# A change to a kernel

A Trainium2 kernel in Tile for eight cores. Each change is traced through the code before it is run; then its result is given, and at the end why.

## The inputs

From the reference program:

~~~python
kernel_name = 'mk_xattn_ffn_d2_seqx_r4_952b55'
~~~

The reference program's inputs, by name, type and shape, before any split over the cores:

~~~text
x: bfloat16 [8, 256, 256]
ctx_1024: bfloat16 [8, 256, 256]
L0_ffn_w_gate: bfloat16 [768, 256]
L0_ffn_w_up: bfloat16 [768, 256]
L0_ffn_w_down: bfloat16 [256, 768]
L1_xattn_Wq: bfloat16 [256, 256]
L1_xattn_bq: bfloat16 [256]
L1_xattn_Wk: bfloat16 [256, 256]
L1_xattn_bk: bfloat16 [256]
L1_xattn_Wv: bfloat16 [256, 256]
L1_xattn_bv: bfloat16 [256]
L1_xattn_Wo: bfloat16 [256, 256]
L1_xattn_bo: bfloat16 [256]
L1_ffn_W1: bfloat16 [8, 256, 512]
L1_ffn_b1: bfloat16 [8, 512]
L1_ffn_W2: bfloat16 [8, 512, 256]
L1_ffn_b2: bfloat16 [8, 256]
L1_ffn_Wr: bfloat16 [256, 8]
L1_ffn_br: bfloat16 [8]
~~~

## The kernel

This version passes the check below. Parts that the changes do not touch are left out, as marked.

~~~python
from concourse import mybir
import numpy as np
import ml_dtypes
BF = mybir.dt.bfloat16
F = mybir.dt.float32
I16 = mybir.dt.int16
I32 = mybir.dt.int32
U16 = mybir.dt.uint16
ALU = mybir.AluOpType
AX = mybir.AxisListType
ACT = mybir.ActivationFunctionType
CORES = ("core_a", "core_b", "hbm")
QMAX = 32767.0
NEG = -1.0e30
BOUND2 = 57600.0
def input_shard_spec():
    return {
        "x": (CORES, None, None),
        "ctx_1024": (CORES, None, None),
        "L0_ffn_w_gate": (CORES, None),
        "L0_ffn_w_up": (CORES, None),
        "L0_ffn_w_down": (CORES, None),
    }
def _mask():
# ... lines 25 to 29 left out
    return np.tile(m, (4, 8)).astype(ml_dtypes.bfloat16)
def _consts(nc):
    ident = nc.inline_tensor(np.eye(128, dtype=np.float32).astype(ml_dtypes.bfloat16), name="c_ident")
    identf = nc.inline_tensor(np.eye(128, dtype=np.float32), name="c_identf")
    mask = nc.inline_tensor(_mask(), name="c_mask")
    sel = np.zeros((2, 2, 128), np.float32)
    sel[0, 0] = 1
    sel[1, 1] = 1
    sel = nc.inline_tensor(sel, name="c_sel")
    blk = nc.inline_tensor(np.repeat(np.eye(4, dtype=np.float32), 32, axis=0).astype(ml_dtypes.bfloat16), name="c_blk")
    desc = nc.inline_tensor(np.tile(np.arange(8, 0, -1, dtype=np.float32), (128, 2)), name="c_desc")
    return ident, identf, mask, sel, desc, blk
def kernel(tc, ins, outs):
    nc = tc.nc
    out = outs[0]
    mm = nc.tensor.matmul
    V = nc.vector
    A = nc.scalar
    P = nc.gpsimd
    x, ctx = ins["x"], ins["ctx_1024"]
    c_ident, c_identf, c_mask, c_sel, c_desc, c_blk = _consts(nc)
    E = mybir.EngineType
    with (
        tc.manual_schedule(engines={E.PE, E.DVE, E.Activation, E.Pool}),
        tc.sbuf_pool(name="sb", bufs=1) as sp,
        tc.sbuf_pool(name="rot", bufs=3) as rp,
        tc.psum_pool(name="ps2", bufs=2) as pp2,
        tc.psum_pool(name="ps1", bufs=4) as pp1,
    ):
        def sb(shape, dt, name):
            return sp.tile(shape, dt, name=name)
        def ps2(dt=F):
            return pp2.tile([128, 2, 512 if dt is F else 1024], dt, name="w2b", tag="w2b")
        def ps1(dt=F):
            return pp1.tile([128, 512 if dt is F else 1024], dt, name="w1b", tag="w1b")
# ... lines 65 to 70 left out
        identf = sb([128, 128], F, "identf")
        sel = sb([2, 2, 128], F, "sel")
        desc = sb([128, 2, 8], F, "desc")
        blk = sb([128, 4], BF, "blk")
# ... lines 75 to 78 left out
        wr = sb([128, 2, 8], BF, "wr")
        br = sb([1, 8], BF, "br")
        b1 = sb([32, 128], BF, "b1")
        b2 = sb([8, 256], BF, "b2")
        w1 = sb([128, 8, 2, 512], BF, "w1")
        w2 = sb([128, 8, 4, 256], BF, "w2")
        ones = sb([128, 512], BF, "ones")
        mhalf = sb([128, 2, 1], F, "mhalf")
        xn0 = sb([128, 2, 272], BF, "xn0")
        wqT = sb([128, 2, 2, 16, 32], BF, "wqT")
        V1 = sb([128, 2, 16, 17], BF, "V1")
        gst = sb([2, 4], F, "gst")
        P.memset(ct[:, :, 256:272], 0.0)
        P.memset(xn0[:, :, 256:272], 0.0)
        P.memset(mhalf[:], -0.5)
        V.memset(vA[:, :, :, 16:32], 1.0)
# ... lines 95 to 98 left out
        V.memset(gst[:], 0.0)
        def load(eng, dst, src):
            eng.dma_start(out=dst, in_=src)
        S = nc.sync
# ... lines 103 to 109 left out
        for i in range(4):
            base = (i % 2) * 128 + (i // 2) * 64
            load(S, vA[:, :, i, 0:16], ctx[0, base : base + 64, :].rearrange("(g s) (h d) -> (s h) g d", s=8, d=16))
        for n, nm in enumerate(("Wq", "Wk", "Wv", "Wo")):
            load(S, wx[:, n], ins["L1_xattn_" + nm].rearrange("(t p) c -> p t c", p=128))
        def load1(e):
            load(S, w1[:, e : e + 2].rearrange("p e k f -> p (e k) f"), ins["L1_ffn_W1"][e : e + 2].rearrange("e (k p) f -> p (e k) f", p=128))
        def load2(eng, e):
            load(eng, w2[:, e : e + 2].rearrange("p e k f -> p (e k) f"), ins["L1_ffn_W2"][e : e + 2].rearrange("e (k p) f -> p (e k) f", p=128))
        load1(0)
        load(S, identf[:], c_identf[:])
        load(S, sel[:], c_sel[:])
        load(S, blk[:], c_blk[:])
        load1(2)
        for n, nm in enumerate(("bq", "bk")):
            load(S, bst[:, n], ins["L1_xattn_" + nm].rearrange("(o c) -> o c", o=1))
        for n, nm in enumerate(("bv", "bo")):
            load(S, bvo[:, n], ins["L1_xattn_" + nm].rearrange("(o c) -> o c", o=1))
        load1(4)
        load(S, desc[:].rearrange("p a b -> p (a b)"), c_desc[:])
        load(S, wr[:], ins["L1_ffn_Wr"].rearrange("(k p) e -> p k e", p=128))
        load(S, br[:], ins["L1_ffn_br"].rearrange("(o c) -> o c", o=1))
        load1(6)
        load(S, b1[:], ins["L1_ffn_b1"].rearrange("e (k f) -> (e k) f", f=128))
        load(S, b2[:], ins["L1_ffn_b2"][:, :])
        load2(S, 0)
        gu_all = sb([128, 4, 8, 96], BF, "gu_all")
        dn_all = sb([128, 6, 8, 32], BF, "dn_all")
        evs = [sb([2, 8, 1], F, f"ev{r}") for r in range(4)]
        every = [sb([128, 8, 256], BF, f"every{t}") for t in range(2)]
        with tc.collective(
            replica_groups=[list(range(8))],
            shared_outs=[gu_all[:], dn_all[:]] + [e[:] for e in every + evs],
            sems=8,
        ) as cc:
            def bcast(dst, src, sem, pat):
                cc.remote_dma_broadcast_einops(dst, src, remote_sem=cc.sems[sem], repeat=pat)
                cc.wait_inc(cc.sems[sem], 16, acquire=[dst])
            def warm(n):
                w = ps1()
                for _ in range(n):
                    mm(w[:, 0:256], lhsT=ident[:], rhs=ones[:, 0:256], start=True, stop=True)
            def stats(src, tag):
                st = sb([128, 2, 6], F, "st" + tag)
                mv = sb([128, 2, 2], F, "mv" + tag)
                rs = sb([128, 2, 1], F, "rs" + tag)
                for t in range(2):
                    V.bn_stats(st[:, t], src[:, t])
                for t in range(2):
                    V.bn_aggr(mv[:, t], st[:, t])
                V.tensor_scalar(rs[:], mv[:, :, 1:2], 1e-5, None, ALU.add)
                P.tensor_tensor(rs[:], rs[:], mhalf[:], ALU.pow)
                return mv, rs
            def head_transpose_k(src, dst):
                w = ps2()
                wv = w[:].rearrange("p b (h s) -> p (b h) s", s=64)
# ... lines 166 to 175 left out
            def head_transpose_q(src, dst):
                for b in range(2):
                    w = ps1()
                    wv = w[:].rearrange("p (h s) -> p h s", s=32)
                    for h in range(16):
                        for i in range(4):
                            base = 64 * (i // 2) + 32 * b
                            mm(
                                wv[32 * i : 32 * i + 32, h],
                                lhsT=src[:, i % 2, 16 * h : 16 * h + 32],
                                rhs=ident[:, base : base + 32],
                                start=True, stop=True, tile_position=(0, 32 * i),
                            )
                    (A.copy if b else V.tensor_copy)(dst[:, 32 * b : 32 * b + 32].rearrange("p s h -> p h s"), wv)
            def transpose_tok(src, w):
                for k in range(2):
                    for t in range(2):
                        nc.tensor.transpose(w[:, 256 * k + 128 * t : 256 * k + 128 * t + 128], src[:, t, 128 * k : 128 * k + 128], ident[:])
            def transpose_two(src, dst):
                for k in range(2):
                    w = ps1(BF)
# ... lines 197 to 203 left out
            qT = sb([128, 64, 16], BF, "qT")
# ... lines 205 to 212 left out
            wv3 = wraw[:].rearrange("p m (b k) -> p (m b) k", k=32)
            am = sb([96, 24], F, "am")
            V.tensor_reduce(am[:], wv3, AX.X, ALU.max, apply_absolute_value=True)
            ws = sb([96, 24], F, "ws")
            V.tensor_scalar(ws[:], am[:], 1.0 / 7.0, 1e-12, ALU.mult, ALU.max)
            wri = sb([96, 24], F, "wri")
            V.reciprocal(wri[:], ws[:])
            wq = sb([96, 24, 32], F, "wq")
            P.tensor_tensor(wq[:], wv3, wri[:].unsqueeze(2).to_broadcast([96, 24, 32]), ALU.mult)
            P.memset(wqT[:], 0.0)
            head_transpose_q(xn0, qT)
            PT = sb([128, 4, 8, 32], BF, "PT")
            nmx = sb([128, 4, 8], BF, "nmx")
            pe = sb([128, 4, 8, 32], BF, "pe")
# ... lines 227 to 305 left out
            x1 = sb([128, 2, 256], F, "x1")
# ... lines 307 to 323 left out
            wvoT = sb([128, 2, 2, 256], BF, "wvoT")
            b1T = sb([128, 32], F, "b1T")
            KT = sb([128, 4, 256], BF, "KT")
            bcol = sb([128, 2, 4], F, "bcol")
            bvT = sb([128, 2], BF, "bvT")
            bob = sb([128, 256], F, "bob")
            k2m = sb([4, 1], F, "k2m")
            def prep_w(n):
                w = ps1(BF)
                transpose_tok(wx[:, n], w)
                if n < 2:
                    A.copy(wqT[:, n, :, :, 0:16], w[:, 0:512].rearrange("p (k h d) -> p k h d", k=2, d=16))
                else:
                    A.copy(wvoT[:, n - 2], w[:, 0:512].rearrange("p (k c) -> p k c", k=2))
            def prep_bias():
                w = ps1()
                for n in range(2):
                    for hg in range(4):
                        mm(w[:, 4 * n + hg : 4 * n + hg + 1], lhsT=bqk[:, n, 4 * hg : 4 * hg + 4].rearrange("p h d -> p (h d)"), rhs=ones[0:1, 0:1], start=True, stop=True)
                for k in range(2):
                    mm(w[:, 8 + k : 9 + k], lhsT=bvo[0:1, 0, 128 * k : 128 * k + 128], rhs=ones[0:1, 0:1], start=True, stop=True)
                A.copy(bcol[:].rearrange("p n g -> p (n g)"), w[:, 0:8])
                A.copy(bvT[:], w[:, 8:10])
            def proj(dst_ps, n, src, hg):
                o = dst_ps[:, 256 * (hg % 2) : 256 * (hg % 2) + 256]
                for k in range(2):
                    mm(o, lhsT=wqT[:, n, k, 4 * hg : 4 * hg + 4].rearrange("p h d -> p (h d)"), rhs=src[:, k], start=(k == 0), stop=(k == 1))
                return o
            def prep_kv():
                for hp in range(2):
                    w = ps1()
                    o = [proj(w, 1, cT, hg) for hg in (2 * hp, 2 * hp + 1)]
                    for b in range(2):
                        hg = 2 * hp + b
                        A.activation(KT[:, hg], o[b], ACT.Identity, bias=bcol[:, 1, hg : hg + 1])
                w = ps1()
                for t in range(2):
                    for k in range(2):
                        mm(w[:, 256 * t : 256 * t + 256], lhsT=cT[:, k, 128 * t : 128 * t + 128], rhs=wvoT[:, 0, k], start=(k == 0), stop=(k == 1))
                A.copy(V1[:, :, :, 0:16], w[:].rearrange("p (t h d) -> p t h d", t=2, d=16))
            def prep_o():
                w = ps2(BF)
                nc.tensor.transpose(w[:, 0, 0:32], b1[:], ident[0:32, 0:32])
                A.copy(b1T[:], w[:, 0, 0:32])
                w = ps2()[:, 0]
                mm(w[:, 0:256], lhsT=ones[0:1, 0:128], rhs=bvo[:, 1], start=True, stop=False)
                for k in range(2):
                    mm(w[:, 0:256], lhsT=bvT[:, k : k + 1].to_broadcast([128, 128]), rhs=wvoT[:, 1, k], start=False, stop=(k == 1))
                A.copy(bob[:], w[:, 0:256])
            def norm2(src, dst, tag, pool=None):
                sq = sb([128, 4, 256], BF, "sq" + tag)
                V.tensor_tensor(sq[:], src[:], src[:], ALU.mult)
                part = sb([4, 2], F, "sp" + tag)
                for b in range(2):
                    w = ps1() if pool else ps2()[:, 0]
                    mm(w[0:4, 0:512], lhsT=blk[:], rhs=sq[:, 2 * b : 2 * b + 2].rearrange("p g s -> p (g s)"), start=True, stop=True)
                    V.tensor_reduce(part[:, b : b + 1], w[0:4, 0:512], AX.X, ALU.max)
                V.tensor_reduce(dst[:], part[:], AX.X, ALU.max)
            prep_bias()
            prep_w(1)
            prep_w(2)
            prep_w(0)
            prep_kv()
            def send_max(loc, n, r):
                tp = ps2()
                nc.tensor.transpose(tp[0:n, 0, 0:128], loc[:], identf[:])
                V.tensor_reduce(gst[0:n, r : r + 1], tp[0:n, 0, 0:128], AX.X, ALU.max)
                bcast(evs[r][:], gst[:, r : r + 1], 2 + r, "R p f -> S p R f")
            def recv_max(n, r, floor):
                gp = ps2()
                for f in range(n):
                    mm(gp[:, 0, 8 * f : 8 * f + 8], lhsT=sel[:, f], rhs=evs[r][:].rearrange("p r f -> p (r f)"), start=True, stop=True)
                u = sb([128, n], F, f"gu{r}")
                inv = sb([128, n], F, f"gi{r}")
                junk = sb([128, 8 * n], F, f"gj{r}")
                for f in reversed(range(n)):
                    V.tensor_scalar(junk[:, 8 * f : 8 * f + 8], gp[:, 0, 8 * f : 8 * f + 8], 1.0 / QMAX, floor, ALU.mult, ALU.max, accum_out=u[:, f : f + 1])
                V.reciprocal(inv[:], u[:])
                return u, inv
            def floor_over(s, tag):
                f = sb([128, 1], F, "fl" + tag)
                V.reciprocal(f[:], s)
                V.tensor_scalar(f[:], f[:], 1e-12, None, ALU.mult)
                return f[:]
# ... lines 408 to 417 left out
            xn1 = sb([128, 2, 256], F, "xn1")
            for t in range(2):
                V.tensor_scalar(xn1[:, t], yc[:, t], rs1[:, t], None, ALU.mult)
            xp = [ps1(), ps1()]
            for t in range(2):
                for k in range(2):
                    nc.tensor.transpose(xp[k][:, 128 * t : 128 * t + 128], xn1[:, t, 128 * k : 128 * k + 128], identf[:])
            prep_w(3)
            warm(3)
            s1, i1 = recv_max(1, 0, 1e-12)
            xi = sb([128, 2, 256], I16, "xi")
            xq = sb([128, 2, 256], BF, "xq")
            V.tensor_scalar(xi[:, 0], xp[0][:, 0:256], i1[:], None, ALU.mult)
            A.activation(xi[:, 1], xp[1][:, 0:256], ACT.Copy, scale=i1[:])
            for e in (2, 4, 6):
                load2(A, e)
            for k in range(2):
                V.tensor_copy(xq[:, k], xi[:, k])
            fl2 = floor_over(s1[:], "2")
            guv = gu_all[:].rearrange("p (m k) r i -> p m k (r i)", m=2)
            p01 = [[ps1(), ps1()] for _ in range(2)]
            p2 = ps2()
            def piece(m, p):
                return p01[p][m][:] if p < 2 else p2[:, m]
            lp = sb([128, 2, 3], F, "lp")
            for p in range(3):
                for m in range(2):
                    for c in (2 * p, 2 * p + 1):
                        for k in range(2):
                            mm(piece(m, p)[:, 256 * (c % 2) : 256 * (c % 2) + 256], lhsT=guv[:, m, k, 128 * c : 128 * c + 128], rhs=xq[:, k], start=(k == 0), stop=(k == 1))
                    if p < 2:
                        V.tensor_reduce(lp[:, m, p : p + 1], piece(m, p), AX.X, ALU.max, apply_absolute_value=True)
            for m in range(2):
                V.tensor_reduce(lp[:, m, 2:3], piece(m, 2), AX.X, ALU.max, apply_absolute_value=True)
            lg = sb([128, 2], F, "lg")
            V.tensor_reduce(lg[:], lp[:], AX.X, ALU.max)
            send_max(lg, 2, 1)
            prep_o()
            norm2(KT, k2m, "k")
            u2, i2 = recv_max(2, 1, fl2)
            nu = sb([128, 3, 512], I16, "nu")
            ng = sb([128, 3, 512], I16, "ng")
            th = sb([128, 3, 512], F, "th")
            nsg = sb([128, 3, 512], U16, "nsg")
            ff = sb([128, 3, 512], F, "ff")
            l3 = sb([128, 3], F, "l3")
            s2 = sb([128, 2], F, "s2")
            hsg = sb([128, 1], F, "hsg")
            V.tensor_scalar(hsg[:], u2[:, 1:2], s1[:], 0.5, ALU.mult, ALU.mult)
            for p in range(3):
                A.activation(ng[:, p], piece(1, p), ACT.Copy, scale=i2[:, 1:2])
                A.activation(th[:, p], ng[:, p], ACT.Tanh, scale=hsg[:])
                P.tensor_scalar(nsg[:, p], th[:, p], 32768.0, 32768.0, ALU.mult, ALU.add)
            V.tensor_scalar(nu[:, 0], piece(0, 0), i2[:, 0:1], None, ALU.mult)
            V.tensor_scalar(s2[:], u2[:], s1[:], None, ALU.mult)
            r3 = sb([128, 1], F, "r3")
            V.tensor_scalar(r3[:], s2[:, 1:2], 1.0 / 65536.0, None, ALU.mult)
            fl3 = floor_over(r3[:], "3")
            V.tensor_scalar(nu[:, 1], piece(0, 1), i2[:, 0:1], None, ALU.mult)
            for p in range(3):
                V.tensor_tensor(ff[:, p], ng[:, p], nsg[:, p], ALU.mult)
                V.tensor_reduce(l3[:, p : p + 1], ff[:, p], AX.X, ALU.max, apply_absolute_value=True)
            l3m = sb([128, 1], F, "l3m")
            V.tensor_reduce(l3m[:], l3[:], AX.X, ALU.max)
            send_max(l3m, 1, 2)
            V.tensor_scalar(nu[:, 2], piece(0, 2), i2[:, 0:1], None, ALU.mult)
            u3, i3 = recv_max(1, 2, fl3)
            nf = sb([128, 3, 512], I16, "nf")
            l4 = sb([128, 3], F, "l4")
            for p in range(3):
                if p == 1:
                    A.activation(nf[:, p], ff[:, p], ACT.Copy, scale=i3[:])
                else:
                    V.tensor_scalar(nf[:, p], ff[:, p], i3[:], None, ALU.mult)
                V.tensor_tensor(ff[:, p], nf[:, p], nu[:, p], ALU.mult)
                V.tensor_reduce(l4[:, p : p + 1], ff[:, p], AX.X, ALU.max, apply_absolute_value=True)
            l4m = sb([128, 1], F, "l4m")
            V.tensor_reduce(l4m[:], l4[:], AX.X, ALU.max)
            warm(24)
            send_max(l4m, 1, 3)
            r4 = sb([128, 1], F, "r4")
            V.scalar_tensor_tensor(r4[:], u3[:], r3[:], s2[:, 0:1], ALU.mult, ALU.mult)
            fl4 = floor_over(r4[:], "4")
            warm(3)
            u4, i4 = recv_max(1, 3, fl4)
            no = sb([128, 3, 512], I16, "no")
            nob = sb([128, 6, 256], BF, "nob")
            V.tensor_scalar(no[:, 0], ff[:, 0], i4[:], None, ALU.mult)
            A.activation(no[:, 1], ff[:, 1], ACT.Copy, scale=i4[:])
            V.tensor_copy(nob[:, 0:2], no[:, 0].rearrange("p (c s) -> p c s", c=2))
            V.tensor_scalar(no[:, 2], ff[:, 2], i4[:], None, ALU.mult)
            V.tensor_copy(nob[:, 2:4], no[:, 1].rearrange("p (c s) -> p c s", c=2))
            V.tensor_copy(nob[:, 4:6], no[:, 2].rearrange("p (c s) -> p c s", c=2))
            s4 = sb([128, 1], F, "s4")
            V.tensor_scalar(s4[:], u4[:], r4[:], None, ALU.mult)
            dp = ps2()
            for c in range(6):
                kk = (c % 2) * 3 + c // 2
                for t in range(2):
                    mm(dp[:, t, 0:256], lhsT=nob[:, c, 128 * t : 128 * t + 128], rhs=dn_all[:, kk].rearrange("p r o -> p (r o)"), start=(c == 0), stop=(c == 5))
            x2 = sb([128, 2, 256], F, "x2")
            for t in range(2):
                V.scalar_tensor_tensor(x2[:, t], dp[:, t, 0:256], s4[:], x1[:, t], ALU.mult, ALU.add)
            warm(16)
            xn2 = sb([128, 2, 256], BF, "xn2")
            mv2, rs2 = stats(x2[:], "2")
            x2b = sb([128, 2, 256], F, "x2b")
            for t in range(2):
# ... lines 526 to 530 left out
            Qa = sb([128, 4, 256], BF, "Qa")
            for hg in range(4):
# ... lines 533 to 535 left out
                else:
                    V.tensor_scalar(Qa[:, hg], o, bcol[:, 0, hg : hg + 1], None, ALU.add)
            On = sb([128, 2, 256], BF, "On")
            rcd = sb([128, 2, 16], F, "rcd")
            q2m = sb([4, 1], F, "q2m")
            flag = sb([1, 1], I32, "flag")
            nd = [ps1(), ps1()]
            ndv = [n_[:, 0:272].rearrange("p (t h d) -> p t h d", t=2, d=17) for n_ in nd]
            pxs = [sb([128, 2, 2, 256], BF, f"pexp{n}") for n in range(8)]
            def st(n):
                hg, hp = n // 2, n % 2
                s = ps2()
                for kt in range(2):
                    for h4 in (2 * hp, 2 * hp + 1):
                        mm(
                            s[:, h4 % 2, 256 * kt : 256 * kt + 256],
                            lhsT=KT[32 * h4 : 32 * h4 + 32, hg, 128 * kt : 128 * kt + 128],
                            rhs=Qa[32 * h4 : 32 * h4 + 32, hg, :],
                            start=True, stop=True, tile_position=(32 * h4, 0),
                        )
                px = pxs[n]
                A.activation(px[:].rearrange("p b k q -> p b (k q)"), s[:], ACT.Exp, scale=0.25)
            def pv(n):
                px = pxs[n]
                for b in range(2):
                    for qt in range(2):
                        for kt in range(2):
                            mm(
                                ndv[n // 4][:, qt, (2 * n + b) % 8], lhsT=px[:, b, kt, 128 * qt : 128 * qt + 128],
                                rhs=V1[:, kt, 2 * n + b], start=(kt == 0), stop=(kt == 1),
                            )
            def normalize(half):
                hs = slice(8 * half, 8 * half + 8)
                for t in range(2):
                    V.reciprocal(rcd[:, t, hs], ndv[half][:, t, :, 16])
                    V.tensor_tensor(
                        On[:, t, 128 * half : 128 * half + 128].rearrange("p (h d) -> p h d", d=16), ndv[half][:, t, :, 0:16],
                        rcd[:, t, hs].unsqueeze(2).to_broadcast([128, 8, 16]), ALU.mult,
                    )
            def run(lo, hi):
                st(lo)
                for n in range(lo, hi):
                    if n + 1 < hi:
                        st(n + 1)
                    pv(n)
            ngm = sb([128, 4, 2, 4, 32], BF, "ngm")
            def true_max():
                P.memset(ngm[:], 0.0)
                for hg in range(4):
                    for hp in range(2):
                        s = ps2()
                        for h4 in (2 * hp, 2 * hp + 1):
                            for qt in range(2):
                                mm(
                                    s[:, h4 % 2, 256 * qt : 256 * qt + 256],
                                    lhsT=Qa[32 * h4 : 32 * h4 + 16, hg, 128 * qt : 128 * qt + 128],
                                    rhs=KT[32 * h4 : 32 * h4 + 16, hg, :],
                                    start=True, stop=True, tile_position=(32 * h4, 0),
                                )
                        V.tensor_reduce(
                            ngm[:, hg, :, 2 * hp : 2 * hp + 2, 16].rearrange("p q h -> p h q"),
                            s[:].rearrange("p b (q k) -> p b q k", q=2), AX.X, ALU.max, negate=True,
                        )
                    mp = ps1()
                    for qt in range(2):
                        mm(mp[:, 128 * qt : 128 * qt + 128], lhsT=ngm[:, hg, qt].rearrange("p h d -> p (h d)"), rhs=ident[:], start=True, stop=True)
                    V.tensor_tensor(Qa[:, hg], mp[:, 0:256], Qa[:, hg], ALU.add)
            st(0)
            st(1)
            norm2(Qa, q2m, "q", ps1)
            pv(0)
            st(2)
            fp = ps1()
            mm(fp[0:1, 0:1], lhsT=q2m[:], rhs=k2m[:], start=True, stop=True)
            V.tensor_scalar(flag[:], fp[0:1, 0:1], BOUND2, None, ALU.is_gt)
            pv(1)
            st(3)
            pv(2)
            st(4)
            pv(3)
            normalize(0)
            st(5)
            pv(4)
            fv = nc.values_load(flag[0:1, 0:1], engines=[E.PE, E.DVE, E.Activation, E.Pool])
            with tc.If(fv != 0):
                true_max()
                run(0, 4)
                normalize(0)
# ... lines 624 to 630 left out
            pv(7)
            normalize(1)
            OT = sb([128, 2, 256], BF, "OT")
            op = ps2()
            for k in range(2):
                w = ps1(BF)
                for t in range(2):
                    nc.tensor.transpose(w[:, 128 * t : 128 * t + 128], On[:, t, 128 * k : 128 * k + 128], ident[:])
                A.copy(OT[:, k], w[:, 0:256])
            for k in range(2):
                for t in range(2):
                    mm(op[:, t, 0:256], lhsT=OT[:, k, 128 * t : 128 * t + 128], rhs=wvoT[:, 1, k], start=(k == 0), stop=(k == 1))
            x3 = sb([128, 2, 256], F, "x3")
            for t in range(2):
                V.tensor_tensor(x3[:, t], op[:, t, 0:256], x2b[:, t], ALU.add)
            warm(14)
            xn3 = sb([128, 2, 256], BF, "xn3")
            mv3, rs3 = stats(x3[:], "3")
            for t in range(2):
                V.tensor_scalar(xn3[:, t], x3[:, t], mv3[:, t, 0:1], rs3[:, t], ALU.subtract, ALU.mult)
# ... lines 651 to 655 left out
            mine = sb([128, 2, 256], BF, "mine")
            ohb = sb([128, 2, 8], BF, "ohb")
            ohT = sb([8, 256], BF, "ohT")
            def router():
                rlp = ps1()
                rl = rlp[:, 0:16].rearrange("p (t e) -> p t e", t=2)
                for t in range(2):
                    mm(rl[:, t], lhsT=ones[0:1, 0:128], rhs=br[:], start=True, stop=False)
                    for k in range(2):
                        mm(rl[:, t], lhsT=xT3[:, k, 128 * t : 128 * t + 128], rhs=wr[:, k], start=False, stop=(k == 1))
                return rl
# ... lines 667 to 685 left out
            def up(e, nv):
                hz = [ps1(), ps1()]
                for f in range(4):
                    for k in range(2):
                        mm(hz[f // 2][:, 256 * (f % 2) : 256 * (f % 2) + 256], lhsT=w1[:, e, k, 128 * f : 128 * f + 128], rhs=xT3[:, k], start=(k == 0), stop=(k == 1))
                for f in range(4):
                    hv = hz[f // 2][:, 256 * (f % 2) : 256 * (f % 2) + 256]
                    bias = b1T[:, 4 * e + f : 4 * e + f + 1]
                    if f < 2 or not nv:
                        A.activation(hTs[e][:, f], hv, ACT.Relu, bias=bias)
                    else:
                        V.tensor_scalar(hTs[e][:, f], hv, bias, 0.0, ALU.add, ALU.max)
            def down(e, t):
                y = ps2()[:, 0]
                for f in range(4):
                    mm(y[:, 0:256], lhsT=hTs[e][:, f, 128 * t : 128 * t + 128], rhs=w2[:, e, f], start=(f == 0), stop=(f == 3))
                V.scalar_tensor_tensor((mine if e == 7 else acc)[:, t], y[:, 0:256], oh[:, t, e : e + 1], (x3 if e == 0 else acc)[:, t], ALU.mult, ALU.add)
            def emit(t):
                bcast(every[t][:], mine[:, t], 6 + t, "R p f -> S p R f")
                nc.sync.dma_start(out=out[:, 128 * t : 128 * t + 128, :].rearrange("r p c -> p r c"), in_=every[t][:])
            rl = router()
            up(0, 0)
# ... lines 708 to 723 left out
~~~

## The check

Each version is built for the chip and then run in the instruction-level simulator with its race detector on. The run must end, and the outputs must be finite and agree with the reference within bounds. A version can fail by a data race, a semaphore race, a deadlock, NaN or inf, wrong values, a read of memory that it has not written, or a refusal by the build. The simulator fills memory that was never written with NaN and refuses most reads of bytes that still belong to an earlier tile. Tile gives a tile its slot at its first write; tiles of one tag take their slots in the order in which the code first writes them, while other ready work may be reordered; a deadlock over slots is found when the kernel is built. The race detector takes semaphore waits and drains, with what follows from them, as order. Queue order serves between TensorE's matmuls and transposes, except in the row-tile case below; on another engine it does not order a compute instruction's write after an earlier compute instruction's read, whatever the distance. It also counts as data races, when nothing orders them, two engines on one PSUM bank and 32-partition quadrant, reads included; two matmuls from different row tiles of one tiling mode into one bank and quadrant; and two Pool instructions in which different Q7 cores both read or both write the same 16 partitions, the cores being counted from each operand's start partition. A wait on an engine's compute instruction covers its earlier compute instructions. Most reads of SBUF or PSUM bytes last written under another tensor's name are refused, padding included.

## Change 1, to the kernel above

~~~diff
--- before.py
+++ after.py
@@ -12,6 +12,7 @@
 CORES = ("core_a", "core_b", "hbm")
 QMAX = 32767.0
 NEG = -1.0e30
+NEGF = 0.2786
 BOUND2 = 57600.0
 def input_shard_spec():
     return {
@@ -50,7 +51,7 @@
     c_ident, c_identf, c_mask, c_sel, c_desc, c_blk = _consts(nc)
     E = mybir.EngineType
     with (
-        tc.manual_schedule(engines={E.PE, E.DVE, E.Activation, E.Pool}),
+        tc.manual_schedule(engines={E.PE, E.DVE, E.Activation, E.Pool, E.SP}),
         tc.sbuf_pool(name="sb", bufs=1) as sp,
         tc.sbuf_pool(name="rot", bufs=3) as rp,
         tc.psum_pool(name="ps2", bufs=2) as pp2,
@@ -87,7 +88,7 @@
         xn0 = sb([128, 2, 272], BF, "xn0")
         wqT = sb([128, 2, 2, 16, 32], BF, "wqT")
         V1 = sb([128, 2, 16, 17], BF, "V1")
-        gst = sb([2, 4], F, "gst")
+        gst = sb([2, 6], F, "gst")
         P.memset(ct[:, :, 256:272], 0.0)
         P.memset(xn0[:, :, 256:272], 0.0)
         P.memset(mhalf[:], -0.5)
@@ -112,35 +113,41 @@
             load(S, vA[:, :, i, 0:16], ctx[0, base : base + 64, :].rearrange("(g s) (h d) -> (s h) g d", s=8, d=16))
         for n, nm in enumerate(("Wq", "Wk", "Wv", "Wo")):
             load(S, wx[:, n], ins["L1_xattn_" + nm].rearrange("(t p) c -> p t c", p=128))
-        def load1(e):
-            load(S, w1[:, e : e + 2].rearrange("p e k f -> p (e k) f"), ins["L1_ffn_W1"][e : e + 2].rearrange("e (k p) f -> p (e k) f", p=128))
-        def load2(eng, e):
-            load(eng, w2[:, e : e + 2].rearrange("p e k f -> p (e k) f"), ins["L1_ffn_W2"][e : e + 2].rearrange("e (k p) f -> p (e k) f", p=128))
-        load1(0)
+        def load1(e, k):
+            load(S, w1[:, e, k], ins["L1_ffn_W1"][e, 128 * k : 128 * k + 128, :])
+        def load2(e, k):
+            load(S, w2[:, e, 2 * k : 2 * k + 2], ins["L1_ffn_W2"][e, 256 * k : 256 * k + 256, :].rearrange("(k p) f -> p k f", p=128))
         load(S, identf[:], c_identf[:])
         load(S, sel[:], c_sel[:])
         load(S, blk[:], c_blk[:])
-        load1(2)
         for n, nm in enumerate(("bq", "bk")):
             load(S, bst[:, n], ins["L1_xattn_" + nm].rearrange("(o c) -> o c", o=1))
         for n, nm in enumerate(("bv", "bo")):
             load(S, bvo[:, n], ins["L1_xattn_" + nm].rearrange("(o c) -> o c", o=1))
-        load1(4)
-        load(S, desc[:].rearrange("p a b -> p (a b)"), c_desc[:])
-        load(S, wr[:], ins["L1_ffn_Wr"].rearrange("(k p) e -> p k e", p=128))
-        load(S, br[:], ins["L1_ffn_br"].rearrange("(o c) -> o c", o=1))
-        load1(6)
-        load(S, b1[:], ins["L1_ffn_b1"].rearrange("e (k f) -> (e k) f", f=128))
-        load(S, b2[:], ins["L1_ffn_b2"][:, :])
-        load2(S, 0)
+        for e in range(5):
+            for k in range(2):
+                load1(e, k)
+        def load_rest():
+            load(S, b1[:], ins["L1_ffn_b1"].rearrange("e (k f) -> (e k) f", f=128))
+            load(S, b2[:], ins["L1_ffn_b2"][:, :])
+            load(S, desc[:].rearrange("p a b -> p (a b)"), c_desc[:])
+            load(S, wr[:], ins["L1_ffn_Wr"].rearrange("(k p) e -> p k e", p=128))
+            load(S, br[:], ins["L1_ffn_br"].rearrange("(o c) -> o c", o=1))
+            for e in range(5, 8):
+                for k in range(2):
+                    load1(e, k)
+        def load_w2(lo, hi):
+            for e in range(lo, hi):
+                for k in range(2):
+                    load2(e, k)
         gu_all = sb([128, 4, 8, 96], BF, "gu_all")
         dn_all = sb([128, 6, 8, 32], BF, "dn_all")
-        evs = [sb([2, 8, 1], F, f"ev{r}") for r in range(4)]
+        evs = [sb([2, 8, 1], F, f"ev{r}") for r in range(6)]
         every = [sb([128, 8, 256], BF, f"every{t}") for t in range(2)]
         with tc.collective(
             replica_groups=[list(range(8))],
             shared_outs=[gu_all[:], dn_all[:]] + [e[:] for e in every + evs],
-            sems=8,
+            sems=10,
         ) as cc:
             def bcast(dst, src, sem, pat):
                 cc.remote_dma_broadcast_einops(dst, src, remote_sem=cc.sems[sem], repeat=pat)
@@ -186,7 +193,7 @@
                                 rhs=ident[:, base : base + 32],
                                 start=True, stop=True, tile_position=(0, 32 * i),
                             )
-                    (A.copy if b else V.tensor_copy)(dst[:, 32 * b : 32 * b + 32].rearrange("p s h -> p h s"), wv)
+                    (V.tensor_copy if b else A.copy)(dst[:, 32 * b : 32 * b + 32].rearrange("p s h -> p h s"), wv)
             def transpose_tok(src, w):
                 for k in range(2):
                     for t in range(2):
@@ -213,6 +220,7 @@
             wv3 = wraw[:].rearrange("p m (b k) -> p (m b) k", k=32)
             am = sb([96, 24], F, "am")
             V.tensor_reduce(am[:], wv3, AX.X, ALU.max, apply_absolute_value=True)
+            head_transpose_q(xn0, qT)
             ws = sb([96, 24], F, "ws")
             V.tensor_scalar(ws[:], am[:], 1.0 / 7.0, 1e-12, ALU.mult, ALU.max)
             wri = sb([96, 24], F, "wri")
@@ -220,7 +228,7 @@
             wq = sb([96, 24, 32], F, "wq")
             P.tensor_tensor(wq[:], wv3, wri[:].unsqueeze(2).to_broadcast([96, 24, 32]), ALU.mult)
             P.memset(wqT[:], 0.0)
-            head_transpose_q(xn0, qT)
+            fence = sb([128, 4], BF, "fence")
             PT = sb([128, 4, 8, 32], BF, "PT")
             nmx = sb([128, 4, 8], BF, "nmx")
             pe = sb([128, 4, 8, 32], BF, "pe")
@@ -327,7 +335,7 @@
             bcol = sb([128, 2, 4], F, "bcol")
             bvT = sb([128, 2], BF, "bvT")
             bob = sb([128, 256], F, "bob")
-            k2m = sb([4, 1], F, "k2m")
+            k2m = sb([1, 1], F, "k2m")
             def prep_w(n):
                 w = ps1(BF)
                 transpose_tok(wx[:, n], w)
@@ -356,6 +364,7 @@
                     for b in range(2):
                         hg = 2 * hp + b
                         A.activation(KT[:, hg], o[b], ACT.Identity, bias=bcol[:, 1, hg : hg + 1])
+            def prep_v():
                 w = ps1()
                 for t in range(2):
                     for k in range(2):
@@ -370,36 +379,45 @@
                 for k in range(2):
                     mm(w[:, 0:256], lhsT=bvT[:, k : k + 1].to_broadcast([128, 128]), rhs=wvoT[:, 1, k], start=False, stop=(k == 1))
                 A.copy(bob[:], w[:, 0:256])
-            def norm2(src, dst, tag, pool=None):
-                sq = sb([128, 4, 256], BF, "sq" + tag)
-                V.tensor_tensor(sq[:], src[:], src[:], ALU.mult)
-                part = sb([4, 2], F, "sp" + tag)
-                for b in range(2):
-                    w = ps1() if pool else ps2()[:, 0]
-                    mm(w[0:4, 0:512], lhsT=blk[:], rhs=sq[:, 2 * b : 2 * b + 2].rearrange("p g s -> p (g s)"), start=True, stop=True)
-                    V.tensor_reduce(part[:, b : b + 1], w[0:4, 0:512], AX.X, ALU.max)
-                V.tensor_reduce(dst[:], part[:], AX.X, ALU.max)
+            sqs = sb([128, 4, 256], BF, "sqs")
+            ncol = sb([128, 2], F, "ncol")
+            def square(src):
+                V.tensor_tensor(sqs[:], src[:], src[:], ALU.mult)
+            def norm_mm(n):
+                w = ps1()
+                for hg in range(4):
+                    for t in range(2):
+                        mm(w[:, 8 * hg + 4 * t : 8 * hg + 4 * t + 4], lhsT=sqs[:, hg, 128 * t : 128 * t + 128], rhs=blk[:], start=True, stop=True)
+                V.tensor_reduce(ncol[:, n : n + 1], w[:, 0:32], AX.X, ALU.max)
+            def norm_max(n, dst):
+                w = ps1()
+                nc.tensor.transpose(w[0:1, 0:128], ncol[:, n : n + 1], identf[:])
+                V.tensor_reduce(dst[:], w[0:1, 0:128], AX.X, ALU.max)
             prep_bias()
             prep_w(1)
+            prep_w(0)
             prep_w(2)
-            prep_w(0)
             prep_kv()
+            def local_max(loc, n, r):
+                tp = ps2()[:, 0]
+                nc.tensor.transpose(tp[0:n, 0:128], loc[:], identf[:])
+                V.tensor_reduce(gst[0:n, r : r + 1], tp[0:n, 0:128], AX.X, ALU.max)
+            def share_max(r):
+                bcast(evs[r][:], gst[:, r : r + 1], 2 + r, "R p f -> S p R f")
             def send_max(loc, n, r):
-                tp = ps2()
-                nc.tensor.transpose(tp[0:n, 0, 0:128], loc[:], identf[:])
-                V.tensor_reduce(gst[0:n, r : r + 1], tp[0:n, 0, 0:128], AX.X, ALU.max)
-                bcast(evs[r][:], gst[:, r : r + 1], 2 + r, "R p f -> S p R f")
-            def recv_max(n, r, floor):
+                local_max(loc, n, r)
+                share_max(r)
+            def spread(n, r):
                 gp = ps2()
                 for f in range(n):
                     mm(gp[:, 0, 8 * f : 8 * f + 8], lhsT=sel[:, f], rhs=evs[r][:].rearrange("p r f -> p (r f)"), start=True, stop=True)
-                u = sb([128, n], F, f"gu{r}")
-                inv = sb([128, n], F, f"gi{r}")
-                junk = sb([128, 8 * n], F, f"gj{r}")
-                for f in reversed(range(n)):
-                    V.tensor_scalar(junk[:, 8 * f : 8 * f + 8], gp[:, 0, 8 * f : 8 * f + 8], 1.0 / QMAX, floor, ALU.mult, ALU.max, accum_out=u[:, f : f + 1])
-                V.reciprocal(inv[:], u[:])
-                return u, inv
+                return gp[:, 0]
+            def unit(gp, n, floor, u, inv):
+                V.tensor_scalar(junk[:, 0:n], gp[:, 0:n], 1.0 / QMAX, floor, ALU.mult, ALU.max, accum_out=u)
+                V.reciprocal(inv, u)
+            junk = sb([128, 16], F, "junk")
+            def scal(name):
+                return sb([128, 1], F, name)[:]
             def floor_over(s, tag):
                 f = sb([128, 1], F, "fl" + tag)
                 V.reciprocal(f[:], s)
@@ -418,98 +436,140 @@
             xn1 = sb([128, 2, 256], F, "xn1")
             for t in range(2):
                 V.tensor_scalar(xn1[:, t], yc[:, t], rs1[:, t], None, ALU.mult)
+            prep_v()
             xp = [ps1(), ps1()]
             for t in range(2):
                 for k in range(2):
                     nc.tensor.transpose(xp[k][:, 128 * t : 128 * t + 128], xn1[:, t, 128 * k : 128 * k + 128], identf[:])
+            square(KT)
             prep_w(3)
-            warm(3)
-            s1, i1 = recv_max(1, 0, 1e-12)
+            warm(2)
+            s1, i1 = scal("s1"), scal("i1")
+            unit(spread(1, 0), 8, 1e-12, s1, i1)
+            warm(8)
             xi = sb([128, 2, 256], I16, "xi")
             xq = sb([128, 2, 256], BF, "xq")
-            V.tensor_scalar(xi[:, 0], xp[0][:, 0:256], i1[:], None, ALU.mult)
-            A.activation(xi[:, 1], xp[1][:, 0:256], ACT.Copy, scale=i1[:])
-            for e in (2, 4, 6):
-                load2(A, e)
+            V.tensor_scalar(xi[:, 0], xp[0][:, 0:256], i1, None, ALU.mult)
+            A.activation(xi[:, 1], xp[1][:, 0:256], ACT.Copy, scale=i1)
             for k in range(2):
                 V.tensor_copy(xq[:, k], xi[:, k])
-            fl2 = floor_over(s1[:], "2")
+            S.dma_start(out=fence[0:1, 0:4], in_=xq[0:1, 0, 0:4])
+            load_rest()
+            fl2 = floor_over(s1, "2")
             guv = gu_all[:].rearrange("p (m k) r i -> p m k (r i)", m=2)
             p01 = [[ps1(), ps1()] for _ in range(2)]
             p2 = ps2()
             def piece(m, p):
                 return p01[p][m][:] if p < 2 else p2[:, m]
-            lp = sb([128, 2, 3], F, "lp")
-            for p in range(3):
-                for m in range(2):
+            for m in (1, 0):
+                for p in range(3):
                     for c in (2 * p, 2 * p + 1):
                         for k in range(2):
                             mm(piece(m, p)[:, 256 * (c % 2) : 256 * (c % 2) + 256], lhsT=guv[:, m, k, 128 * c : 128 * c + 128], rhs=xq[:, k], start=(k == 0), stop=(k == 1))
-                    if p < 2:
-                        V.tensor_reduce(lp[:, m, p : p + 1], piece(m, p), AX.X, ALU.max, apply_absolute_value=True)
-            for m in range(2):
-                V.tensor_reduce(lp[:, m, 2:3], piece(m, 2), AX.X, ALU.max, apply_absolute_value=True)
+            lgp = sb([128, 2, 3], F, "lgp")
             lg = sb([128, 2], F, "lg")
-            V.tensor_reduce(lg[:], lp[:], AX.X, ALU.max)
+            for p in range(3):
+                V.tensor_reduce(lgp[:, 0, p : p + 1], piece(1, p), AX.X, ALU.min, negate=True)
+                V.tensor_reduce(lgp[:, 1, p : p + 1], piece(1, p), AX.X, ALU.max)
+            V.tensor_reduce(lg[:], lgp[:], AX.X, ALU.max)
             send_max(lg, 2, 1)
-            prep_o()
-            norm2(KT, k2m, "k")
-            u2, i2 = recv_max(2, 1, fl2)
+            lup = sb([128, 3], F, "lup")
+            lu = sb([128, 1], F, "lu")
+            for p in range(3):
+                V.tensor_reduce(lup[:, p : p + 1], piece(0, p), AX.X, ALU.max, apply_absolute_value=True)
+            V.tensor_reduce(lu[:], lup[:], AX.X, ALU.max)
+            send_max(lu, 1, 2)
             nu = sb([128, 3, 512], I16, "nu")
             ng = sb([128, 3, 512], I16, "ng")
             th = sb([128, 3, 512], F, "th")
             nsg = sb([128, 3, 512], U16, "nsg")
+            nf = sb([128, 3, 512], I16, "nf")
             ff = sb([128, 3, 512], F, "ff")
-            l3 = sb([128, 3], F, "l3")
-            s2 = sb([128, 2], F, "s2")
-            hsg = sb([128, 1], F, "hsg")
-            V.tensor_scalar(hsg[:], u2[:, 1:2], s1[:], 0.5, ALU.mult, ALU.mult)
+            gp = spread(2, 1)
+            ug, ig, hsg, gpos = scal("ug"), scal("ig"), scal("hsg"), scal("gpos")
+            unit(gp, 16, fl2, ug, ig)
+            V.tensor_scalar(hsg, ug, s1, 0.5, ALU.mult, ALU.mult)
+            A.activation(ng[:, 0], piece(1, 0), ACT.Copy, scale=ig)
+            V.tensor_scalar(junk[:, 0:8], gp[:, 8:16], 1.0, -3.0e38, ALU.mult, ALU.max, accum_out=gpos)
+            nmax = sb([128, 1], I16, "nmax")
+            V.tensor_scalar(nmax[:], gpos, ig, None, ALU.mult)
+            thm = scal("thm")
+            A.activation(thm, nmax[:], ACT.Tanh, scale=hsg)
             for p in range(3):
-                A.activation(ng[:, p], piece(1, p), ACT.Copy, scale=i2[:, 1:2])
-                A.activation(th[:, p], ng[:, p], ACT.Tanh, scale=hsg[:])
-                P.tensor_scalar(nsg[:, p], th[:, p], 32768.0, 32768.0, ALU.mult, ALU.add)
-            V.tensor_scalar(nu[:, 0], piece(0, 0), i2[:, 0:1], None, ALU.mult)
-            V.tensor_scalar(s2[:], u2[:], s1[:], None, ALU.mult)
-            r3 = sb([128, 1], F, "r3")
-            V.tensor_scalar(r3[:], s2[:, 1:2], 1.0 / 65536.0, None, ALU.mult)
-            fl3 = floor_over(r3[:], "3")
-            V.tensor_scalar(nu[:, 1], piece(0, 1), i2[:, 0:1], None, ALU.mult)
-            for p in range(3):
-                V.tensor_tensor(ff[:, p], ng[:, p], nsg[:, p], ALU.mult)
-                V.tensor_reduce(l3[:, p : p + 1], ff[:, p], AX.X, ALU.max, apply_absolute_value=True)
-            l3m = sb([128, 1], F, "l3m")
-            V.tensor_reduce(l3m[:], l3[:], AX.X, ALU.max)
-            send_max(l3m, 1, 2)
-            V.tensor_scalar(nu[:, 2], piece(0, 2), i2[:, 0:1], None, ALU.mult)
-            u3, i3 = recv_max(1, 2, fl3)
-            nf = sb([128, 3, 512], I16, "nf")
+                A.activation(th[:, p], ng[:, p], ACT.Tanh, scale=hsg)
+                (P if p else V).tensor_scalar(nsg[:, p], th[:, p], 32768.0, 32768.0, ALU.mult, ALU.add)
+                if p == 0:
+                    nsgm = sb([128, 1], U16, "nsgm")
+                    fm, r3, fl3, u3, i3 = (scal(n_) for n_ in ("fm", "r3", "fl3", "u3", "i3"))
+                    V.tensor_scalar(nsgm[:], thm, 32768.0, 32768.0, ALU.mult, ALU.add)
+                    V.tensor_scalar(r3, ug, s1, 1.0 / 65536.0, ALU.mult, ALU.mult)
+                    V.tensor_tensor(fm, nmax[:], nsgm[:], ALU.mult)
+                    V.reciprocal(fl3, r3)
+                    V.tensor_scalar(fl3, fl3, 1e-12, None, ALU.mult)
+                    V.tensor_scalar(u3, fm, 1.0 / QMAX, fl3, ALU.mult, ALU.max)
+                    V.reciprocal(i3, u3)
+                if p < 2:
+                    A.activation(ng[:, p + 1], piece(1, p + 1), ACT.Copy, scale=ig)
+            uu, iu = scal("uu"), scal("iu")
+            unit(spread(1, 2), 8, fl2, uu, iu)
             l4 = sb([128, 3], F, "l4")
-            for p in range(3):
-                if p == 1:
-                    A.activation(nf[:, p], ff[:, p], ACT.Copy, scale=i3[:])
-                else:
-                    V.tensor_scalar(nf[:, p], ff[:, p], i3[:], None, ALU.mult)
+            l4m = sb([128, 1], F, "l4m")
+            def product(p):
+                V.scalar_tensor_tensor(nf[:, p], ng[:, p], i3, nsg[:, p], ALU.mult, ALU.mult)
                 V.tensor_tensor(ff[:, p], nf[:, p], nu[:, p], ALU.mult)
                 V.tensor_reduce(l4[:, p : p + 1], ff[:, p], AX.X, ALU.max, apply_absolute_value=True)
-            l4m = sb([128, 1], F, "l4m")
+            V.tensor_scalar(nu[:, 0], piece(0, 0), iu, None, ALU.mult)
+            for p in (1, 2):
+                A.activation(nu[:, p], piece(0, p), ACT.Copy, scale=iu)
+            S.dma_start(out=fence[0:1, 0:2], in_=nu[0:1, 0, 0:2].bitcast(BF))
+            load_w2(0, 4)
+            flag3 = sb([1, 1], I32, "flag3")
+            V.tensor_scalar(flag3[:], fm[0:1], r3[0:1], NEGF, ALU.mult, ALU.is_lt)
+            for p in range(3):
+                product(p)
             V.tensor_reduce(l4m[:], l4[:], AX.X, ALU.max)
             warm(24)
             send_max(l4m, 1, 3)
-            r4 = sb([128, 1], F, "r4")
-            V.scalar_tensor_tensor(r4[:], u3[:], r3[:], s2[:, 0:1], ALU.mult, ALU.mult)
-            fl4 = floor_over(r4[:], "4")
-            warm(3)
-            u4, i4 = recv_max(1, 3, fl4)
+            prep_o()
+            norm_mm(0)
+            norm_max(0, k2m)
+            r4, fl4 = scal("r4"), None
+            def units4():
+                V.tensor_scalar(r4, u3, r3, s1, ALU.mult, ALU.mult)
+                V.tensor_scalar(r4, r4, uu, None, ALU.mult)
+            units4()
+            l3 = sb([128, 1], F, "l3")
+            V.memset(l3[:], 0.0)
+            fv3 = nc.values_load(flag3[0:1, 0:1], engines=[E.PE, E.DVE])
+            with tc.If(fv3 != 0, preferred_fallthrough_block=False):
+                V.tensor_tensor(ff[:], ng[:], nsg[:], ALU.mult)
+                V.tensor_reduce(l3[:], ff[:].rearrange("p a b -> p (a b)"), AX.X, ALU.max, apply_absolute_value=True)
+                local_max(l3, 1, 4)
+            share_max(4)
+            with tc.If(fv3 != 0, preferred_fallthrough_block=False):
+                unit(spread(1, 4), 8, fl3, u3, i3)
+                for p in range(3):
+                    product(p)
+                V.tensor_reduce(l4m[:], l4[:], AX.X, ALU.max)
+                units4()
+                local_max(l4m, 1, 5)
+            share_max(5)
+            with tc.If(fv3 != 0, preferred_fallthrough_block=False):
+                V.tensor_copy(evs[3][:], evs[5][:])
+            fl4 = floor_over(r4, "4")
+            u4, i4, s4 = scal("u4"), scal("i4"), scal("s4")
+            unit(spread(1, 3), 8, fl4, u4, i4)
             no = sb([128, 3, 512], I16, "no")
             nob = sb([128, 6, 256], BF, "nob")
-            V.tensor_scalar(no[:, 0], ff[:, 0], i4[:], None, ALU.mult)
-            A.activation(no[:, 1], ff[:, 1], ACT.Copy, scale=i4[:])
+            V.tensor_scalar(no[:, 0], ff[:, 0], i4, None, ALU.mult)
+            A.activation(no[:, 1], ff[:, 1], ACT.Copy, scale=i4)
             V.tensor_copy(nob[:, 0:2], no[:, 0].rearrange("p (c s) -> p c s", c=2))
-            V.tensor_scalar(no[:, 2], ff[:, 2], i4[:], None, ALU.mult)
+            V.tensor_scalar(no[:, 2], ff[:, 2], i4, None, ALU.mult)
             V.tensor_copy(nob[:, 2:4], no[:, 1].rearrange("p (c s) -> p c s", c=2))
             V.tensor_copy(nob[:, 4:6], no[:, 2].rearrange("p (c s) -> p c s", c=2))
-            s4 = sb([128, 1], F, "s4")
-            V.tensor_scalar(s4[:], u4[:], r4[:], None, ALU.mult)
+            S.dma_start(out=fence[0:1, 0:4], in_=nob[0:1, 5, 0:4])
+            load_w2(4, 8)
+            V.tensor_scalar(s4, u4, r4, None, ALU.mult)
             dp = ps2()
             for c in range(6):
                 kk = (c % 2) * 3 + c // 2
@@ -517,7 +577,7 @@
                     mm(dp[:, t, 0:256], lhsT=nob[:, c, 128 * t : 128 * t + 128], rhs=dn_all[:, kk].rearrange("p r o -> p (r o)"), start=(c == 0), stop=(c == 5))
             x2 = sb([128, 2, 256], F, "x2")
             for t in range(2):
-                V.scalar_tensor_tensor(x2[:, t], dp[:, t, 0:256], s4[:], x1[:, t], ALU.mult, ALU.add)
+                V.scalar_tensor_tensor(x2[:, t], dp[:, t, 0:256], s4, x1[:, t], ALU.mult, ALU.add)
             warm(16)
             xn2 = sb([128, 2, 256], BF, "xn2")
             mv2, rs2 = stats(x2[:], "2")
@@ -537,7 +597,7 @@
                     V.tensor_scalar(Qa[:, hg], o, bcol[:, 0, hg : hg + 1], None, ALU.add)
             On = sb([128, 2, 256], BF, "On")
             rcd = sb([128, 2, 16], F, "rcd")
-            q2m = sb([4, 1], F, "q2m")
+            q2m = sb([1, 1], F, "q2m")
             flag = sb([1, 1], I32, "flag")
             nd = [ps1(), ps1()]
             ndv = [n_[:, 0:272].rearrange("p (t h d) -> p t h d", t=2, d=17) for n_ in nd]
@@ -579,8 +639,8 @@
                         st(n + 1)
                     pv(n)
             ngm = sb([128, 4, 2, 4, 32], BF, "ngm")
+            P.memset(ngm[:], 0.0)
             def true_max():
-                P.memset(ngm[:], 0.0)
                 for hg in range(4):
                     for hp in range(2):
                         s = ps2()
@@ -602,12 +662,12 @@
                     V.tensor_tensor(Qa[:, hg], mp[:, 0:256], Qa[:, hg], ALU.add)
             st(0)
             st(1)
-            norm2(Qa, q2m, "q", ps1)
+            square(Qa)
+            norm_mm(1)
             pv(0)
             st(2)
-            fp = ps1()
-            mm(fp[0:1, 0:1], lhsT=q2m[:], rhs=k2m[:], start=True, stop=True)
-            V.tensor_scalar(flag[:], fp[0:1, 0:1], BOUND2, None, ALU.is_gt)
+            norm_max(1, q2m)
+            V.tensor_scalar(flag[:], q2m[:], k2m[:], BOUND2, ALU.mult, ALU.is_gt)
             pv(1)
             st(3)
             pv(2)
@@ -616,8 +676,8 @@
             normalize(0)
             st(5)
             pv(4)
-            fv = nc.values_load(flag[0:1, 0:1], engines=[E.PE, E.DVE, E.Activation, E.Pool])
-            with tc.If(fv != 0):
+            fv = nc.values_load(flag[0:1, 0:1], engines=[E.PE, E.DVE, E.Activation])
+            with tc.If(fv != 0, preferred_fallthrough_block=False):
                 true_max()
                 run(0, 4)
                 normalize(0)
@@ -631,18 +691,17 @@
             pv(7)
             normalize(1)
             OT = sb([128, 2, 256], BF, "OT")
-            op = ps2()
             for k in range(2):
                 w = ps1(BF)
                 for t in range(2):
                     nc.tensor.transpose(w[:, 128 * t : 128 * t + 128], On[:, t, 128 * k : 128 * k + 128], ident[:])
                 A.copy(OT[:, k], w[:, 0:256])
-            for k in range(2):
-                for t in range(2):
-                    mm(op[:, t, 0:256], lhsT=OT[:, k, 128 * t : 128 * t + 128], rhs=wvoT[:, 1, k], start=(k == 0), stop=(k == 1))
             x3 = sb([128, 2, 256], F, "x3")
             for t in range(2):
-                V.tensor_tensor(x3[:, t], op[:, t, 0:256], x2b[:, t], ALU.add)
+                op = ps1()
+                for k in range(2):
+                    mm(op[:, 0:256], lhsT=OT[:, k, 128 * t : 128 * t + 128], rhs=wvoT[:, 1, k], start=(k == 0), stop=(k == 1))
+                V.tensor_tensor(x3[:, t], op[:, 0:256], x2b[:, t], ALU.add)
             warm(14)
             xn3 = sb([128, 2, 256], BF, "xn3")
             mv3, rs3 = stats(x3[:], "3")
@@ -696,12 +755,12 @@
                     else:
                         V.tensor_scalar(hTs[e][:, f], hv, bias, 0.0, ALU.add, ALU.max)
             def down(e, t):
-                y = ps2()[:, 0]
+                y = ps1()[:] if t else ps2()[:, 0]
                 for f in range(4):
                     mm(y[:, 0:256], lhsT=hTs[e][:, f, 128 * t : 128 * t + 128], rhs=w2[:, e, f], start=(f == 0), stop=(f == 3))
                 V.scalar_tensor_tensor((mine if e == 7 else acc)[:, t], y[:, 0:256], oh[:, t, e : e + 1], (x3 if e == 0 else acc)[:, t], ALU.mult, ALU.add)
             def emit(t):
-                bcast(every[t][:], mine[:, t], 6 + t, "R p f -> S p R f")
+                bcast(every[t][:], mine[:, t], 8 + t, "R p f -> S p R f")
                 nc.sync.dma_start(out=out[:, 128 * t : 128 * t + 128, :].rearrange("r p c -> p r c"), in_=every[t][:])
             rl = router()
             up(0, 0)
~~~

### Trace

1. The diff, in order.
- NEGF is added; E.SP joins manual_schedule; gst becomes [2,6].
- load1 and load2 load smaller blocks on S; the loads split into load_rest and load_w2; evs grows to 6 and sems to 10.
- head_transpose_q swaps its copy engines and is called earlier; a fence tile is added.
- k2m becomes [1,1]; prep_v is split off; norm2 becomes square, norm_mm and norm_max (tag w1b).
- prep_w is reordered; send_max and recv_max become local_max, share_max, spread and unit, with a shared junk.
- The FFN: gate pieces run first, two broadcasts (r=1,2), the gate maximum is derived locally, and fallback Ifs use r=4,5 on PE and DVE.
- The flag is q2m*k2m; the ngm memset leaves the If; Pool leaves the values_load engines.
- op and half of y move to w1b; emit uses semaphores 8 and 9.

2. Indices. share_max uses `2 + r`, r=0..5, so semaphores 2 to 7; emit uses 8 and 9; `sems=10` covers them, and 0 and 1 stay for the weights. Each r is broadcast once, so no wait can be met by another round's increments. gst columns 0..5 exist, and `V.memset(gst[:], 0.0)` gives row 1 and unconditionally sent columns a value.

3. Weight blocks. `load1(e, k)` writes `w1[:, e, k]` from rows 128k..128k+127: the old "(k p)" layout. e=0..4 come early, 5..7 in load_rest. `load2(e, k)` writes f-blocks 2k,2k+1 from rows 256k..256k+255, matching `w2[:, e, f]`. load_w2(0,4) and (4,8) cover all eight. b1 is read in prep_o, after load_rest in the code; desc, wr, br and b2 are used by the router part by their printed uses. pick, bias2 and bias2b are partly left out.

4. Could SP in program order deadlock on its fences? The first waits on xq, which needs evs[0], sent earlier. The second waits on nu[:,0], which needs evs[2], sent earlier. The third waits on nob, after share_max(3..5). Every fence depends only on preceding code, so no cycle closes, even if the remote sends share SP. `nu[0:1, 0, 0:2].bitcast(BF)` keeps the 2-byte width; fence is only written.

5. head_transpose_q moves above ws, wri and wq, none of which write xn0 or qT; columns 256:272 are memset earlier. Column tiles 32i land in distinct quadrants as before.

6. Preparation. prep_w(1), (0), (2), then prep_kv reads wqT[:,1] and bcol; prep_v reads wvoT[:,0], written by prep_w(2). The zero of wqT precedes the copies. Closed.

7. Norms. norm_mm: lhsT is [128,128], rhs blk [128,4], output 4 columns at 8hg+4t: first 0:4, middle (hg=2,t=0) 16:20, last 28:32. All 32 read columns are written. Each group is one matmul with start, so no clearing by a later first_mm harms a sum: the Trainium skill's PSUM page says only bits are cleared, not data. The transpose of ncol[:,n] gives [1,128]. sqs is overwritten by square(Qa) after norm_mm(0) in program order, and Tile tracks that write after read. The product of the largest squared norms bounds every squared score, so the threshold stays safe.

8. PSUM slots: w2b has 2 slots of two banks, w1b has 4, eight banks in all. At spread(1,0), xp holds two w1b; prep_w(3) and warm take the other two in turn. Gate matmuls first write p01[0][1], p01[1][1], p2, then p01[0][0] and p01[1][0]; xp is freed by the two xi reads, which xq needs anyway. Then p2 holds one w2b slot. The other serves the transpose for lg, the one for lu, gp of r=1 and gp of r=2, in that order. Is gp of r=1 held past spread(1,2)? Its last read, the gpos line, precedes it. p01 is freed by nu[:,0] and nu[:,1], before warm(24). No slot cycle.

9. Bank conflicts. Activation reads piece(1,p) while DVE may read piece(0,p): p01[p][m] are separate tiles, and p2[:,0] and p2[:,1] separate banks. DVE's reductions and Activation's rereads of one bank are serialized by Tile.

10. Gate arithmetic. lg column 0 is -min and column 1 max; `unit(gp, 16, ...)` gives the absolute maximum over both. gpos takes columns 8:16, the positive maximum. nmax, thm and nsgm repeat ng, th and nsg for that element, and fm is its integer product. Where could a larger magnitude hide? Only on the negative branch of silu, whose magnitude stays below 0.2786. `fm*r3 < NEGF` sends exactly that case to the fallback, as r3 = ug*s1/65536 makes fm*r3 the real value. A negative gpos gives negative fm, so the flag is set and u3 takes fl3, finite. All inputs are global, so the eight cores agree.

11. Operands. `V.tensor_scalar(r4, u3, r3, s1, ...)` has two fp32 pointers, as the skill's VectorE page requires one shared dtype. `scalar_tensor_tensor` into I16 takes I16, a pointer and U16. It drops one intermediate rounding, at most about one quantum. All start at partition 0, so the two-quadrant case does not arise.

12. Fallback. The first If holds DVE work and one PE transpose; the second PE and DVE; the third a DVE copy. `engines=[E.PE, E.DVE]` covers all. Is evs[4] or l3 unwritten when skipped? l3 is memset; share_max(4) sends zeros; u3 and i3 keep their values. Does the evs[3] copy race a remote write? `cc.wait_inc(..., acquire=[dst])` for r=3 precedes it and evs[5] is acquired, so all arrivals are ordered. If taken, ff, l4m, u3 and r4 are all recomputed, and fl4 is formed afterwards. r4 = u3*r3*s1*uu equals the old product.

13. Later If. true_max no longer has a Pool instruction; ngm is zeroed before it and written only there. run and normalize use PE, Activation and DVE. The lines after `normalize(0)` in that If are left out, and nothing is guessed of them.

14. Tail. op takes two w1b tiles in succession, each read at once by x3; nd is finished after normalize(1). down with t=1 adds one w1b, while hz of up holds two. Each is drained by DVE or Activation with no need of later PE work, so PE order ends. Each op group runs k=0,1 in its own bank.

15. Weighing: no fault is established. The riskiest new access is the conditional copy `V.tensor_copy(evs[3][:], evs[5][:])` over a shared output, closed by the acquire in bcast for both rounds; next come the conditional PSUM tiles, closed by program order. The remaining risk is in how conditionals meet broadcasts in the builder. The forecast is a pass.

Verdict before the run: it passes the check (chance of passing: 77 in 100).

### Result

The version passed the check.

## Why change 1 passed

A near version failed with a semaphore race:

~~~text
concourse.bass_interp.WorkerRaceCondition: Worker process crashed during simulation: 1 (exit code 1), 2 (exit code 1), 3 (exit code 1), 4 (exit code 1), 5 (exit code 1), 6 (exit code 1), 8 (exit code 1)
Worker 1 raised bass_rust.SemaphoreRace: Pool (I-3220) clears semaphore 107:collective_6_88 from 32 to 0 but is not ordered after these increments of it, which may then land after it:
core 0 (I-1139) (incremented it to 2)
core 1 (I-1139) (incremented it to 20)
core 2 (I-1139) (incremented it to 22)
core 3 (I-1139) (incremented it to 24)
core 5 (I-1139) (incremented it to 26)
core 4 (I-1139) (incremented it to 28)
core 7 (I-1139) (incremented it to 30)
core 6 (I-1139) (incremented it to 32)
[cut]
~~~

From that version to this one (the hunks that bear on the fault; 2 others are left out):

~~~diff
--- before.py
+++ after.py
@@ -399,10 +399,13 @@
             prep_w(2)
             prep_kv()
-            def send_max(loc, n, r, pool=None):
-                tp = (pool or ps2)()
-                tv = tp[:, 0] if pool is None else tp[:]
-                nc.tensor.transpose(tv[0:n, 0:128], loc[:], identf[:])
-                V.tensor_reduce(gst[0:n, r : r + 1], tv[0:n, 0:128], AX.X, ALU.max)
+            def local_max(loc, n, r):
+                tp = ps2()[:, 0]
+                nc.tensor.transpose(tp[0:n, 0:128], loc[:], identf[:])
+                V.tensor_reduce(gst[0:n, r : r + 1], tp[0:n, 0:128], AX.X, ALU.max)
+            def share_max(r):
                 bcast(evs[r][:], gst[:, r : r + 1], 2 + r, "R p f -> S p R f")
+            def send_max(loc, n, r):
+                local_max(loc, n, r)
+                share_max(r)
             def spread(n, r):
                 gp = ps2()
@@ -536,10 +539,13 @@
                 V.tensor_scalar(r4, r4, uu, None, ALU.mult)
             units4()
-            fv3 = nc.values_load(flag3[0:1, 0:1], engines=[E.PE, E.DVE, E.Activation, E.Pool])
-            with tc.If(fv3 != 0) as small:
-                l3 = sb([128, 1], F, "l3")
+            l3 = sb([128, 1], F, "l3")
+            V.memset(l3[:], 0.0)
+            fv3 = nc.values_load(flag3[0:1, 0:1], engines=[E.PE, E.DVE])
+            with tc.If(fv3 != 0, preferred_fallthrough_block=False):
                 V.tensor_tensor(ff[:], ng[:], nsg[:], ALU.mult)
                 V.tensor_reduce(l3[:], ff[:].rearrange("p a b -> p (a b)"), AX.X, ALU.max, apply_absolute_value=True)
-                send_max(l3, 1, 4)
+                local_max(l3, 1, 4)
+            share_max(4)
+            with tc.If(fv3 != 0, preferred_fallthrough_block=False):
                 unit(spread(1, 4), 8, fl3, u3, i3)
                 for p in range(3):
@@ -547,9 +553,8 @@
                 V.tensor_reduce(l4m[:], l4[:], AX.X, ALU.max)
                 units4()
-                send_max(l4m, 1, 5)
+                local_max(l4m, 1, 5)
+            share_max(5)
+            with tc.If(fv3 != 0, preferred_fallthrough_block=False):
                 V.tensor_copy(evs[3][:], evs[5][:])
-            with small.Else():
-                for r in (4, 5):
-                    cc.remote_dma_broadcast_einops(evs[r][:], gst[:, r : r + 1], remote_sem=cc.sems[2 + r], repeat="R p f -> S p R f")
             fl4 = floor_over(r4, "4")
             u4, i4, s4 = scal("u4"), scal("i4"), scal("s4")
~~~

The likeliest place to break was the conditional fallback's two extra broadcasts. `share_max(4)` and `share_max(5)` now stand outside every `tc.If`, so on either path each core sends once per round and announces 16 on its semaphore through `cc.wait_inc(cc.sems[sem], 16, acquire=[dst])`. Eight pushes of 2 meet that count exactly. The zeroed `gst` keeps what the skipped path sends defined.

The near version's taken arm used `send_max`, which announces 16. Its `small.Else()` arm called `cc.remote_dma_broadcast_einops` for r=4 and 5 with no `wait_inc`. By the tools' settled rule, the join pads the lower total up to 16, and the remote increments arrive as well.

The message shows this on `collective_6`, likely `cc.sems[2 + 4]`: core 0 brings it to 2, core 1 to 20. That step of 18 is one push of 2 plus, likely, the pad of 16. The eight pushes then end at 32. The pad could satisfy the announced 16 by itself, so nothing ordered Pool's clear after the real increments.

The deciding rule is the tools' count and join rule; the message confirms that the increments and the clear are unordered. Harm on a chip was not run.

The trace in hindsight. Steps 2 and 12 carried the outcome: one broadcast per round, and `acquire` ordering the evs reads. Neither says that the sends' being outside the Ifs makes the announced 16 equal the arrivals on both paths. Step 15 ranks the `evs[3]` copy first and leaves "how conditionals meet broadcasts" open, so the main risk was only partly closed; the pass settles that doubt in the simulator.

One sentence of step 11 is false: "It drops one intermediate rounding". The old code rounded `ng*nsg` into F `ff`, then multiplied by `i3`; the new code multiplies `ng` by `i3`, then by `nsg`. Two multiplications remain, in another order.

Step 2's "0 and 1 stay for the weights" rests on left-out lines, and so does step 4's "evs[0], sent earlier". Step 3's "by their printed uses" holds for `wr` and `br` only: of `desc` and `b2` no use after the load is printed, and pick, bias2 and bias2b appear nowhere in the printed code. Step 10's "exactly that case" is too strong: the flag is set whenever `fm*r3` is below `NEGF`, whether or not a negative value is larger in magnitude, which costs time but no correctness.

To carry over. When a broadcast sits in a conditional arm, compare for each arm the increments that arrive with the total that `wait_inc` announces there; an arm that sends without announcing can have its count met by the join's padding.
